# A change to a kernel

A Trainium2 kernel in raw Bass. Each change is traced through the code before it is run; then its result is given, and at the end why.

## The inputs

From the reference program:

~~~python
kernel_name = 'mk_conv_attn_hybrid_d4_conv_nchw128_r4_6cc230'
~~~

The reference program's inputs, by name, type and shape:

~~~text
x: float32 [32, 32, 16, 16]
L0_conv_g: float32 [32]
L0_conv_w_qkv: float32 [384, 32]
L0_conv_mem_kv: float32 [2, 4, 32, 4]
L0_conv_w_out: float32 [32, 128]
L0_conv_b_out: float32 [32]
L1_conv_weight_comp: float32 [32, 169]
L1_conv_kpe: float32 [1, 1, 51, 51]
L2_attn_v_matrix: float32 [4, 8, 1, 32, 32]
L2_attn_q_matrix: float32 [4, 8, 1, 32, 32]
L2_ffn_router_w: float32 [32, 8]
L2_ffn_router_b: float32 [8]
L2_ffn_expert_w: float32 [8, 32, 32]
L2_ffn_expert_b: float32 [8, 32]
L3_attn_Wq: float32 [32, 32]
L3_attn_bq: float32 [32]
L3_attn_Wk: float32 [32, 32]
L3_attn_bk: float32 [32]
L3_attn_Wv: float32 [32, 32]
L3_attn_bv: float32 [32]
L3_attn_Wu: float32 [32, 64]
L3_attn_bu: float32 [64]
L3_attn_pos_w: float32 [1023]
L3_attn_ln_gamma: float32 [64]
L3_attn_ln_beta: float32 [64]
L3_attn_Wf: float32 [64, 32]
L3_attn_bf: float32 [32]
L3_ffn_ffn_w1: float32 [33, 19, 32, 128]
L3_ffn_ffn_b1: float32 [33, 19, 128]
L3_ffn_ffn_w2: float32 [33, 19, 128, 32]
L3_ffn_ffn_b2: float32 [33, 19, 32]
L3_ffn_wq: float32 [33, 19, 32, 32]
L3_ffn_wk: float32 [33, 19, 32, 32]
L3_ffn_wv: float32 [33, 19, 32, 32]
L3_ffn_wo: float32 [33, 19, 32, 32]
L3_ffn_attn_mask: bool [33, 19]
L3_ffn_ffn_mask: bool [33, 19]
~~~

## The kernel

This version passes the check below. Parts that the changes do not touch are left out, as marked.

~~~python
# ... lines 1 to 4 stand in the diff
BF16 = mybir.dt.bfloat16
I32 = mybir.dt.int32
ALU = mybir.AluOpType
ACT = mybir.ActivationFunctionType
AXX = mybir.AxisListType.X
B, C, H, W = 32, 32, 16, 16
N = H * W
J, G = 4, 8
S = N // 128
COLS = G * N
CH = 512
NCH = COLS // CH
HEADS, DH = 4, 32
MEM = 4
KS, CONV_P = 51, 13
R = H - 1
# ... lines 21 to 23 left out
LAYERS, ZHEADS = 4, 8
# ... lines 25 to 30 stand in the diff
def normalise_tokens(nc, m, sem, name, parts, outs, eps, mean_w, gamma=None):
    n = len(parts)
    mean_ready = sem(name + "_mean_ready")
    centred = sem(name + "_centred")
    squared = sem(name + "_squared")
# ... lines 36 to 41 stand in the diff
    def ch(t, k):
        return t[:, k * CH:(k + 1) * CH]
    with nc.Block() as block:
        @block.tensor
        def _(pe):
            for k in range(NCH):
                for i in range(n):
                    mm = pe.matmul(ps[:, k, :], mean_w[:, :], ch(parts[i], k), start=(i == 0), stop=(i == n - 1))
# ... lines 50 to 84 stand in the diff
    inv = sem(name + "_inv")
    done = sem(name + "_done")
    with nc.Block() as block:
# ... lines 88 to 93 stand in the diff
                dve.bn_aggr(m.bag[:, 2 * g:2 * g + 2], m.bst[:, 6 * g:6 * g + 6]).then_inc(moments, 1)
            dve.wait_ge(std, 1)
            dve.reciprocal(m.inv8[:, :], m.std8[:, :]).then_inc(inv, 1)
            dve.wait_ge(inv, 1)
            for g in range(G):
                c = slice(g * N, (g + 1) * N)
                dve.tensor_scalar(dst[:, c], src[:, c], m.bag[:, 2 * g:2 * g + 1], m.inv8[:, g:g + 1],
                                  ALU.subtract, ALU.mult).then_inc(done, 1)
        @block.scalar
# ... lines 103 to 108 stand in the diff
    ek, ekt, vt, qt, qf = m.r0, m.r1, m.r2, m.r3, m.r0
    xn = m.tmpA
    squared = sem("la_squared")
# ... lines 112 to 117 stand in the diff
    knegmax_ready = sem("la_knegmax_ready")
# ... lines 119 to 154 left out
    with nc.Block() as block:
        @block.tensor
# ... lines 157 to 164 stand in the diff
                j, g = unit(u)
                rows = slice(32 * j, 32 * j + 32)
# ... lines 167 to 177 left out
            def transposes(w):
                p, u = divmod(w, UN)
                j, g = unit(u)
                if p == 0:
# ... lines 182 to 184 left out
                    src, ready = ek, kt_ready
# ... lines 186 to 240 left out
        def _(dve):
# ... lines 242 to 260 stand in the diff
                j, g = unit(u)
# ... lines 262 to 269 left out
            dve.tensor_tensor(m.em[:, :].rearrange("p (b m) -> p b m", m=MEM),
                              m.memk[:, None, :].broadcast_to([128, B, MEM]),
                              m.knegmax[:, :, None].broadcast_to([128, B, MEM]), ALU.add).then_inc(memshift_done, 1)
# ... lines 273 to 314 left out
            dve.tensor_tensor(m.w2[:, :, :], ps[:, 4:6, :].rearrange("p a (b c) -> p (a b) c", c=C),
                              m.ksum[:, :, None].broadcast_to([128, B, C]), ALU.mult).then_inc(w2_scaled, 1)
            for k in range(NCH):
                c = slice(k * CH, (k + 1) * CH)
                dve.wait_ge(out_ready, k + 1)
                dve.scalar_tensor_tensor(m.x[:, c], ps[:, k, :], m.bout[:, 0:1], m.x[:, c],
                                         ALU.add, ALU.add).then_inc(added, 1)
        @block.scalar
        def _(act):
# ... lines 324 to 332 stand in the diff
                ready, dst, done = (kt_ready, ekt, kt_copied) if p == 0 else (qt_ready, qf, qt_copied)
# ... lines 334 to 348 left out
            for u in range(UN):
# ... lines 350 to 354 left out
                if u == 6:
                    act.wait_ge(memt_ready, 1)
                    act.activation(m.emt[:, :], ps[:, 4, 0:128], ACT.Copy).then_inc(memt_copied, 1)
# ... lines 358 to 366 left out
        @block.gpsimd
# ... lines 368 to 374 stand in the diff
    yt_ready = sem("cv_zt_ready")
    yt_copied = sem("cv_zt_copied")
    classes = sem("cv_classes")
    stored = sem("cv_stored")
    loaded = sem("cv_loaded")
    t_ready = sem("cv_t_ready")
    t_copied_a = sem("cv_t_copied_a")
# ... lines 382 to 387 stand in the diff
    out_loaded = sem("cv_out_loaded")
    added = sem("cv_added")
    NT = H * S
    with nc.Block() as block:
        @block.sync
        def _(sp):
            sp.wait_ge(classes, CLASSES)
            sp.dma_start(m.scratch_w, m.wclass[:, :, :]).then_inc(stored, 16)
            sp.wait_ge(stored, 16)
            for half, dst in enumerate((m.bl, m.br)):
                for q in range(8):
# ... lines 399 to 404 stand in the diff
                    dst = m.scratch_x.rearrange("b (ci cc) n -> cc b ci n", cc=4)[cc]
                    sp.dma_start(dst[:, 4 * h:4 * h + 4, :], m.co[32 * cc:32 * cc + 32, 4 * h:4 * h + 4, :])\
                        .then_inc(out_stored, 16)
            sp.wait_ge(out_stored, 8 * 16)
# ... lines 409 to 412 left out
        def _(pool):
            wc = m.wcomp[:, :].rearrange("c (a b) -> c a b", a=CONV_P)
            for q, (lo, hi) in enumerate(CLASS_SPANS):
                n = hi - lo + 1
                pool.tensor_copy(m.wclass[:, :, R - hi:R - lo + 1],
                                 wc[:, CLASS0:CLASS0 + CLASSES, CLASS0 + q:CLASS0 + q + 1]
                                 .broadcast_to([C, CLASSES, n])).then_inc(classes, 1)
        @block.tensor
        def _(pe):
            for q in range(NCH):
                for i in range(4):
# ... lines 424 to 432 stand in the diff
                if w < 4:
# ... lines 434 to 436 left out
                onehot, weights = ((m.ol, m.bl), (m.orr, m.br))[s]
                pe.matmul(ps[:, w % 4, :], onehot[:, (R - y) * W:(R - y + 8) * W],
# ... lines 439 to 446 stand in the diff
                    for s in range(S):
# ... lines 448 to 453 left out
        def _(act):
# ... lines 455 to 459 left out
            for w in range(0, NT, 2):
                y, s = divmod(w, S)
                act.wait_ge(t_ready, w + 1)
                act.activation(T[:, s, y, :], ps[:, w % 4, :], ACT.Copy).then_inc(t_copied_a, 1)
            for ci in range(C // 4):
                act.wait_ge(out_ready, ci + 1)
                act.activation(m.co[:, ci, :], ps[:, (4 + ci) % 8, 0:N],
# ... lines 467 to 479 stand in the diff
                dve.tensor_tensor(m.x[:, c], m.x[:, c], m.tmpB[:, c], ALU.add).then_inc(added, 1)
def linear_transformer(nc, m, sem):
    ps = m.ps
# ... lines 483 to 613 left out
    ps = m.ps
# ... lines 615 to 671 left out
            def step(ins):
                nonlocal n
                ins.then_inc(steps, 1)
                n += 1
                dve.wait_ge(steps, n)
# ... lines 677 to 723 left out
        def _(act):
            act.wait_ge(steps, 16)
            act.activation(m.lg[:, :], m.lg[:, :], ACT.Exp).then_inc(exp_done, 1)
            gt_ps = ps[:, 1:3, :].rearrange("p a n -> p (a n)").bitcast(BF16)
            for h in range(2):
                act.wait_ge(gt_ready, h + 1)
                act.activation(m.gt[:, h * 1024:(h + 1) * 1024], gt_ps[:, h * 1024:(h + 1) * 1024],
                               ACT.Copy).then_inc(gt_copied, 1)
        @block.gpsimd
        def _(pool):
            pool.memset(m.gparts[:, :, 3, :], 0.0).then_inc(parts_made, 1)
def squared_attention(nc, m, sem):
    ps = m.ps
# ... lines 737 to 746 left out
    sel_made = sem("sa_sel_made")
# ... lines 748 to 772 left out
    def diagonal(u):
        return m.att[:, u % SLOTS, :, :].rearrange("p k (d n) -> p k d n", n=128)[:, :, 0::2, :]
    with nc.Block() as block:
        @block.sync
        def _(sp):
            sp.dma_start(m.selqk32[:, :], m.d_selqk).then_inc(sel_loaded, 16)
            for x in range(2):
                for p in range(NPART):
                    if p == 0:
                        sp.wait_ge(cast_done, NCH * (x + 1))
                    else:
                        sp.wait_ge(split, NCH * (3 * x + 2) if p == 1 else 3 * NCH * (x + 1))
                    for j in range(J):
                        sp.dma_start(m.qkstack[32 * p:32 * p + 32, x, j, :],
                                     m.qkparts[32 * j:32 * j + 32, x, p, :]).then_inc(stacked, 16)
        @block.tensor
        def _(pe):
# ... lines 790 to 801 left out
            for g in range(G):
                for s in range(S):
                    mm = pe.matmul(ps[:, 4 + g // 2, (g % 2) * N:(g % 2) * N + N],
                                   vtok[:, (2 * g + s) * 128:(2 * g + s + 1) * 128], m.relt[:, s, :],
# ... lines 806 to 812 stand in the diff
                    pe.wait_ge(arranged[x], (w - 4) // 2 + 1)
                pe.matmul(ps[:, w % 4, :], m.selqk[0:32 * NPART, x, hp, :],
                          m.qkstack[0:32 * NPART, x, j, k * CH:(k + 1) * CH],
                          start=True, stop=True).then_inc(arranged_ready, 1)
            def scores(u):
# ... lines 818 to 824 left out
                for s in range(S):
                    for k in range(2):
                        rows = slice(64 * k, 64 * k + 64)
# ... lines 828 to 901 left out
        def _(act):
            for x in range(2):
                for k in range(NCH):
                    c = slice(k * CH, (k + 1) * CH)
                    act.wait_ge(projected, NCH * x + k + 1)
                    act.activation(exact[x][:, c], ps[:, NCH * x + k, :], ACT.Silu,
                                   bias=m.bqk[:, x:x + 1]).then_inc(silu_done, 1)
# ... lines 909 to 917 left out
            def silu(u):
# ... lines 919 to 921 left out
                act.activation(a, a, ACT.Silu, scale=1.0 / AHD).then_inc(act_done, 1)
# ... lines 923 to 928 left out
            silu(NU - 2)
# ... lines 930 to 935 stand in the diff
            pool.wait_ge(v_done, NCH)
# ... lines 937 to 941 left out
            for u in range(1, NU, 2):
                pool.wait_ge(causal_done, u + 1)
                pool.tensor_tensor(diagonal(u), diagonal(u), diagonal(u), ALU.mult).then_inc(diag_squared[1], 1)
    gamma = [(m.gam[:, i:i + 1], m.bet[:, i:i + 1]) for i in range(2)]
    normalise_tokens(nc, m, sem, "sa_norm", [m.sa, m.pa], [m.sa, m.pa], EPS_A, m.blkmean64, gamma)
# ... lines 947 to 953 left out
        def _(pe):
            for i in range(2):
                for k in range(NCH):
                    pe.matmul(ps[:, 4 * i + k, :], m.wubd[:, i, :], z[:, k * CH:(k + 1) * CH],
                              start=True, stop=True).then_inc(u_ready, 1)
            for k in range(NCH):
                pe.wait_ge(gated, NCH + k + 1)
                for i, part in enumerate((m.sa, m.pa)):
                    mm = pe.matmul(ps[:, k, :], m.wfbd[:, i, :], part[:, k * CH:(k + 1) * CH],
                                   start=(i == 0), stop=(i == 1))
                mm.then_inc(f_ready, 1)
# ... lines 965 to 981 left out
        def _(act):
            for k in range(NCH):
                act.wait_ge(f_ready, k + 1)
                act.activation(m.tmpB[:, k * CH:(k + 1) * CH], ps[:, k, :], ACT.Relu,
                               bias=m.bf[:, 0:1]).then_inc(relu_done, 1)
def routed_blocks(nc, m, sem):
    ps = m.ps
# ... lines 989 to 996 left out
    loaded = sem("rb_loaded")
# ... lines 998 to 1232 left out
                def step(ins):
                    nonlocal n
                    ins.then_inc(ctl, 1)
                    n += 1
                    dve.wait_ge(ctl, n)
# ... lines 1238 to 1326 left out
    with nc.Block() as block:
        @block.vector
        def _(dve):
            for k in range(NCH):
                c = slice(k * CH, (k + 1) * CH)
                dve.tensor_tensor(m.x[:, c], m.x[:, c], h[:, c], ALU.add).then_inc(added, 1)
        @block.sync
        def _(sp):
# ... lines 1335 to 1345 stand in the diff
    m.ps = ctx.enter_context(nc.psum_tensor("ps", [128, 8, CH], F32))
    R_ = sb("R", [128, 4 * B * N])
    P_ = sb("P", [128, 2 * COLS])
# ... lines 1349 to 1352 left out
    m.tmpB, m.rstd = Q_[:, 0:COLS], Q_[:, COLS:2 * COLS]
    def view(at, names, dims, dt=F32, base=R_):
        size = 1
        for d in dims:
            size *= d
        t = base[:, at:at + (size // 2 if dt == BF16 else size)]
        if dt != F32:
            t = t.bitcast(dt)
        if len(dims) == 1:
            return t
        letters = "abcde"[:len(dims)]
        kw = {letters[i]: dims[i] for i in range(1, len(dims))}
        return t.rearrange(f"p ({' '.join(letters)}) -> p {' '.join(letters)}", **kw)
    r = B * N
    m.r0, m.r1, m.r2, m.r3 = (view(i * r, "", [B, N]) for i in range(4))
    m.memv_b = view(0, "", [B, 128], base=P_)
    m.ct = view(0, "", [B, 128], base=Q_)
# ... lines 1370 to 1375 stand in the diff
    m.abd = view(at, "", [G, 128]); at += G * 128
    m.pmat = view(at, "", [G, ZHEADS * 32]); at += G * ZHEADS * 32
    m.amat = view(at, "", [G, 32]); at += G * 32
    m.wt = view(at, "", [G, 32]); at += G * 32
    m.rmat = view(at, "", [G, 32]); at += G * 32
    at = 3 * r + COLS + 1024
    m.ewbd = view(at, "", [E, 128])
    m.sele = view(3 * r + 4608 + COLS, "", [E, 128], BF16)
    at = 0
# ... lines 1385 to 1397 left out
    m.selqk = view(COLS, "", [2, 2, 128], BF16, base=P_)
    m.selqk32 = view(COLS + 256, "", [2 * 2 * 128], base=P_)[0:96]
    m.att = view(3 * r, "", [6, 2, 3 * 128])
    m.sa = view(3 * r + 3 * 1536, "", [COLS])
    m.pa = P_[:, 0:COLS]
# ... lines 1403 to 1434 stand in the diff
    m.std8 = sb("std8", [128, G])
    m.inv8 = sb("inv8", [128, G])
    m.kmax = sb("kmax", [128, B])
# ... lines 1438 to 1625 stand in the diff
        def stage(run, *args):
            sems = []
            with ExitStack() as own:
                def sem(name):
                    sems.append(own.enter_context(nc.semaphore(name)))
                    return sems[-1]
                run(nc, m, sem, *args)
                with nc.Block() as block:
                    @block.gpsimd
                    def _(pool):
                        for s in sems:
                            pool.sem_clear(s)
        place(nc, m, ctx)
        m.scratch_w = nc.dram_tensor("scratch_w", [C, CLASSES, 2 * R + 1], F32, kind="Internal").ap()
        m.scratch_x = nc.dram_tensor("scratch_x", [B, C, N], F32, kind="Internal").ap()
# ... lines 1641 to 1652 stand in the diff
        stage(mixture_of_experts)
# ... lines 1654 to 1657 left out
def constants():
# ... lines 1659 to 1672 left out
# ... lines 1673 to 1678 stand in the diff
# ... lines 1679 to 1685 left out
    for name, first, lo in (("ol", 0, -R), ("orr", 1, -R + 8)):
# ... lines 1687 to 1693 left out
def kernel(**inputs):
    import numpy as np
    import concourse.bacc as bacc
# ... lines 1697 to 1736 stand in the diff
    for k, v in arrays.items():
# ... lines 1738 to 1742 left out
~~~

## The check

Each version is built for the chip and then run in the instruction-level simulator with its race detector on. The run must end, and the outputs must be finite and agree with the reference within bounds. A version can fail by a data race, a semaphore race, a deadlock, NaN or inf, wrong values, a read of memory that it has not written, or a refusal by the build. The simulator fills memory that was never written with NaN and refuses most reads of bytes that still belong to an earlier tile. The race detector takes semaphore waits and drains, with what follows from them, as order. Queue order serves between TensorE's matmuls and transposes, except in the row-tile case below; on another engine it does not order a compute instruction's write after an earlier compute instruction's read, whatever the distance. It also counts as data races, when nothing orders them, two engines on one PSUM bank and 32-partition quadrant, reads included; two matmuls from different row tiles of one tiling mode into one bank and quadrant; and two Pool instructions in which different Q7 cores both read or both write the same 16 partitions, the cores being counted from each operand's start partition. A wait on an engine's compute instruction covers its earlier compute instructions. Most reads of SBUF or PSUM bytes last written under another tensor's name are refused, padding included.

## Change 1, to the kernel above

~~~diff
--- before.py
+++ after.py
@@ -1,4 +1,5 @@
 import concourse.bass as bass
+import numpy as np
 from concourse import mybir
 from contextlib import ExitStack
 F32 = mybir.dt.float32
@@ -25,6 +26,8 @@
 E = 8
 AH, AHD = 4, 8
 NB, NOPS, HID = 33, 19, 128
+EARLY = 128 + 2 * 23 * W + 384 + C + MEM + 128 + B + 2 + CONV_P ** 2
+LASTING = 3 * 128 + AH * 32 + 32 + E + J + B + E + 2 * C + 9 + 7 * 128 + J * E + NOPS + NB
 EPS_GN, EPS_T, EPS_A = 1e-5, 1e-5, 1e-3
 class Mem:
     pass
@@ -36,6 +39,7 @@
     var_ready = sem(name + "_var_ready")
     std_ready = sem(name + "_std_ready")
     inverted = sem(name + "_inverted")
+    spread = sem(name + "_spread")
     scaled = sem(name + "_scaled")
     ps = m.ps
     sq = [m.tmpA, m.tmpB]
@@ -50,35 +54,45 @@
                 mm.then_inc(mean_ready, 1)
             for k in range(NCH):
                 pe.wait_ge(squared, n * (k + 1))
-                for i in range(n):
-                    mm = pe.matmul(ps[:, NCH + k, :], mean_w[:, :], ch(sq[i], k), start=(i == 0), stop=(i == n - 1))
-                mm.then_inc(var_ready, 1)
+                for g in (2 * k, 2 * k + 1):
+                    for i in range(n):
+                        mm = pe.matmul(ps[0:B, NCH, 0:N], m.gather[:, g, :], sq[i][:, g * N:(g + 1) * N],
+                                       start=(g == 0 and i == 0), stop=(g == G - 1 and i == n - 1))
+            mm.then_inc(var_ready, 1)
+            pe.wait_ge(inverted, 1)
+            for g in range(G):
+                pe.matmul(ps[:, g // 2, (g % 2) * N:(g % 2) * N + N], m.scatter[:, g, :], m.rstd[0:B, 0:N],
+                          start=True, stop=True).then_inc(spread, 1)
         @block.vector
         def _(dve):
             for k in range(NCH):
                 dve.wait_ge(mean_ready, k + 1)
                 for i in range(n):
                     dve.tensor_tensor(ch(outs[i], k), ch(parts[i], k), ps[:, k, :], ALU.subtract).then_inc(centred, 1)
-            for k in range(NCH):
-                dve.wait_ge(std_ready, k + 1)
-                dve.reciprocal(m.rstd[:, k * CH:(k + 1) * CH], ps[:, k, :]).then_inc(inverted, 1)
-                dve.wait_ge(inverted, k + 1)
+            dve.wait_ge(std_ready, 1)
+            dve.reciprocal(m.rstd[0:B, 0:N], m.rstd[0:B, N:2 * N]).then_inc(inverted, 1)
+            for k in range(NCH):
+                dve.wait_ge(spread, 2 * (k + 1))
                 for i in range(n):
                     o = ch(outs[i], k)
-                    dve.tensor_tensor(o, o, m.rstd[:, k * CH:(k + 1) * CH], ALU.mult).then_inc(scaled, 1)
-                    if gamma:
-                        dve.wait_ge(scaled, 2 * (n * k + i) + 1)
-                        dve.tensor_scalar(o, o, gamma[i][0], gamma[i][1], ALU.mult, ALU.add).then_inc(scaled, 1)
+                    dve.tensor_tensor(o, o, ps[:, k, :], ALU.mult).then_inc(scaled, 1)
         @block.scalar
         def _(act):
             for k in range(NCH):
                 for i in range(n):
                     act.wait_ge(centred, n * k + i + 1)
                     act.activation(ch(sq[i], k), ch(outs[i], k), ACT.Square).then_inc(squared, 1)
-            for k in range(NCH):
-                act.wait_ge(var_ready, k + 1)
-                act.activation(ps[:, k, :], ps[:, NCH + k, :], ACT.Sqrt, bias=eps).then_inc(std_ready, 1)
-def instance_norm(nc, m, sem, name, src, dst):
+            act.wait_ge(var_ready, 1)
+            act.activation(m.rstd[0:B, N:2 * N], ps[0:B, NCH, 0:N], ACT.Sqrt, bias=eps,
+                           scale=1.0 / (C * n)).then_inc(std_ready, 1)
+            if gamma:
+                for k in range(NCH):
+                    for i in range(n):
+                        o = ch(outs[i], k)
+                        act.wait_ge(scaled, n * k + i + 1)
+                        act.activation(o, o, ACT.Identity, bias=gamma[i][1], scale=gamma[i][0])\
+                            .then_inc(centred, 1)
+def instance_norm(nc, m, sem, name, src, dst, src_loaded, beside):
     stats = sem(name + "_stats")
     moments = sem(name + "_moments")
     std = sem(name + "_std")
@@ -88,6 +102,8 @@
         @block.vector
         def _(dve):
             for g in range(G):
+                if src_loaded and g % 2 == 0:
+                    dve.wait_ge(src_loaded, 16 * (g // 2 + 1))
                 dve.bn_stats(m.bst[:, 6 * g:6 * g + 6], src[:, g * N:(g + 1) * N]).then_inc(stats, 1)
             for g in range(G):
                 dve.wait_ge(stats, g + 1)
@@ -103,6 +119,9 @@
         def _(act):
             act.wait_ge(moments, G)
             act.activation(m.std8[:, :], m.bag[:, 1:2 * G:2], ACT.Sqrt, bias=m.eps[:, 0:1]).then_inc(std, 1)
+        @block.sync
+        def _(sp):
+            beside(sp)
 def linear_attention(nc, m, sem):
     ps = m.ps
     UN = G // 2 * J
@@ -112,6 +131,7 @@
     norm2_ready = sem("la_norm2_ready")
     norm_ready = sem("la_norm_ready")
     inv_ready = sem("la_inv_ready")
+    spread = sem("la_spread")
     xn_ready = sem("la_xn_ready")
     proj_ready = sem("la_proj_ready")
     kmax_ready = sem("la_kmax_ready")
@@ -157,8 +177,14 @@
         def _(pe):
             for k in range(NCH):
                 pe.wait_ge(squared, k + 1)
-                pe.matmul(ps[:, 4 + k, :], m.blkone[:, :], m.tmpB[:, k * CH:(k + 1) * CH],
-                          start=True, stop=True).then_inc(norm2_ready, 1)
+                for g in (2 * k, 2 * k + 1):
+                    mm = pe.matmul(ps[0:B, 4, 0:N], m.gather[:, g, :], m.tmpB[:, g * N:(g + 1) * N],
+                                   start=(g == 0), stop=(g == G - 1))
+            mm.then_inc(norm2_ready, 1)
+            pe.wait_ge(inv_ready, 2)
+            for g in range(G):
+                pe.matmul(ps[:, g // 2, (g % 2) * N:(g % 2) * N + N], m.scatter[:, g, :], m.rstd[0:B, 0:N],
+                          start=True, stop=True).then_inc(spread, 1)
             pe.wait_ge(xn_ready, NCH)
             def project(w):
                 p, u = divmod(w, UN)
@@ -242,19 +268,15 @@
             own = sem("la_dve")
             dve.tensor_reduce(m.small[:, 0:1], m.memk[:, :], AXX, ALU.max).then_inc(memmax_ready, 1)
             dve.tensor_scalar(m.gs[:, :], m.gcol[:, :], float(C) ** 0.5, None, ALU.mult).then_inc(own, 1)
+            dve.wait_ge(norm_ready, 1)
+            dve.tensor_scalar(m.rstd[0:B, N:2 * N], m.rstd[0:B, N:2 * N], 1e-12, None, ALU.max).then_inc(inv_ready, 1)
+            dve.wait_ge(inv_ready, 1)
+            dve.reciprocal(m.rstd[0:B, 0:N], m.rstd[0:B, N:2 * N]).then_inc(inv_ready, 1)
+            dve.wait_ge(own, 1)
             for k in range(NCH):
                 c = slice(k * CH, (k + 1) * CH)
-                dve.wait_ge(norm_ready, k + 1)
-                dve.tensor_scalar(m.rstd[:, c], ps[:, k, :], 1e-12, None, ALU.max).then_inc(inv_ready, 1)
-            for k in range(NCH):
-                c = slice(k * CH, (k + 1) * CH)
-                dve.wait_ge(inv_ready, NCH + k if k else NCH)
-                dve.reciprocal(m.rstd[:, c], m.rstd[:, c]).then_inc(inv_ready, 1)
-            dve.wait_ge(own, 1)
-            for k in range(NCH):
-                c = slice(k * CH, (k + 1) * CH)
-                dve.wait_ge(inv_ready, NCH + k + 1)
-                dve.scalar_tensor_tensor(xn[:, c], m.z[:, c], m.gs[:, 0:1], m.rstd[:, c],
+                dve.wait_ge(spread, 2 * (k + 1))
+                dve.scalar_tensor_tensor(xn[:, c], m.z[:, c], m.gs[:, 0:1], ps[:, k, :],
                                          ALU.mult, ALU.mult).then_inc(xn_ready, 1)
             dve.wait_ge(memmax_ready, 1)
             for u in range(UN):
@@ -324,9 +346,8 @@
             for k in range(NCH):
                 c = slice(k * CH, (k + 1) * CH)
                 act.activation(m.tmpB[:, c], m.z[:, c], ACT.Square).then_inc(squared, 1)
-            for k in range(NCH):
-                act.wait_ge(norm2_ready, k + 1)
-                act.activation(ps[:, k, :], ps[:, 4 + k, :], ACT.Sqrt).then_inc(norm_ready, 1)
+            act.wait_ge(norm2_ready, 1)
+            act.activation(m.rstd[0:B, N:2 * N], ps[0:B, 4, 0:N], ACT.Sqrt).then_inc(norm_ready, 1)
             def copy_transposed(p, u):
                 j, g = unit(u)
                 b = j * G + g
@@ -368,7 +389,7 @@
         def _(pool):
             pool.tensor_tensor(m.memv_b[:, :, :], m.memv[:, None, :].broadcast_to([128, B, 128]),
                                m.memmask[:, :, None].broadcast_to([128, B, 128]), ALU.mult).then_inc(memv_masked, 1)
-def peripheral_convolution(nc, m, sem):
+def peripheral_convolution(nc, m, sem, d):
     ps = m.ps
     zt = m.tmpA
     T = m.big
@@ -382,6 +403,8 @@
     t_copied_v = sem("cv_t_copied_v")
     turned = sem("cv_turned")
     turned_copied = sem("cv_turned_copied")
+    made = sem("cv_made")
+    rel_loaded = sem("cv_rel_loaded")
     out_ready = sem("cv_out_ready")
     out_copied = sem("cv_out_copied")
     out_stored = sem("cv_out_stored")
@@ -399,6 +422,11 @@
                     src = bass.AP(tensor=m.scratch_w.tensor, offset=m.scratch_w.offset + (q + half) * (2 * R + 1),
                                   ap=[[1, W], [CLASSES * (2 * R + 1), C], [1, W]])
                     sp.dma_start(dst[16 * q:16 * q + 16, :, :], src).then_inc(loaded, 16)
+            sp.wait_ge(turned_copied, 1)
+            last = d.pos_w.shape[0] - 1
+            for s in range(S):
+                sp.dma_start(m.relt[:, s, :], toeplitz_rows(d.pos_w, last - (N - 1) - 128 * s - 127, 1,
+                                                            (128, [[1, N]]))).then_inc(rel_loaded, 16)
             for h in range(2):
                 sp.wait_ge(out_copied, 4 * (h + 1))
                 for cc in range(4):
@@ -424,9 +452,8 @@
                     t = 4 * q + i
                     mm = pe.transpose(ps[:, q, i * 128:(i + 1) * 128], m.z[:, t * 128:(t + 1) * 128], m.ident[:, :])
                 mm.then_inc(yt_ready, 1)
-            for i, t in enumerate((m.kmat_rev, m.relt)):
-                pe.matmul(ps[:, 4 + i, :], m.exchange[:, :], t[:, :, :].rearrange("p s n -> p (s n)"),
-                          start=True, stop=True).then_inc(turned, 1)
+            pe.matmul(ps[:, 4, :], m.exchange[:, :], m.kmat_rev[:, :, :].rearrange("p s n -> p (s n)"),
+                      start=True, stop=True).then_inc(turned, 1)
             pe.wait_ge(loaded, 16 * 16)
             for w in range(NT):
                 y, s = divmod(w, S)
@@ -439,8 +466,12 @@
                           weights[:, :, :].rearrange("p c x -> p (c x)"), start=True, stop=True).then_inc(t_ready, 1)
             pe.wait_ge(t_copied_a, NT // 2)
             pe.wait_ge(t_copied_v, NT // 2)
-            pe.wait_ge(turned_copied, 2)
+            pe.wait_ge(rel_loaded, 16 * S)
+            pe.matmul(ps[:, 5, :], m.exchange[:, :], m.relt[:, :, :].rearrange("p s n -> p (s n)"),
+                      start=True, stop=True).then_inc(turned, 1)
             for ci in range(C // 4):
+                if ci == 1:
+                    pe.wait_ge(turned_copied, 2)
                 for cc in range(4):
                     c = 4 * ci + cc
                     o = ps[32 * cc:32 * cc + 32, (4 + ci) % 8, 0:N]
@@ -467,13 +498,15 @@
                                ACT.Copy).then_inc(out_copied, 1)
         @block.vector
         def _(dve):
-            for i, t in enumerate((m.kmat, m.relt)):
-                dve.wait_ge(turned, i + 1)
-                dve.tensor_copy(t[:, :, :].rearrange("p s n -> p (s n)"), ps[:, 4 + i, :]).then_inc(turned_copied, 1)
+            dve.wait_ge(turned, 1)
+            dve.tensor_copy(m.kmat[:, :, :].rearrange("p s n -> p (s n)"), ps[:, 4, :]).then_inc(turned_copied, 1)
             for w in range(1, NT, 2):
                 y, s = divmod(w, S)
                 dve.wait_ge(t_ready, w + 1)
                 dve.tensor_copy(T[:, s, y, :], ps[:, w % 4, :]).then_inc(t_copied_v, 1)
+            dve.wait_ge(turned, 2)
+            dve.tensor_copy(m.relt[:, :, :].rearrange("p s n -> p (s n)"), ps[:, 5, :]).then_inc(turned_copied, 1)
+            prepare(dve, m, made)
             dve.wait_ge(out_loaded, 16 * J)
             for k in range(NCH):
                 c = slice(k * CH, (k + 1) * CH)
@@ -806,7 +839,7 @@
                                    start=(s == 0), stop=(s == S - 1))
                 if g % 2:
                     mm.then_inc(pos_ready, 1)
-            pe.wait_ge(sel_made, 1)
+            pe.wait_ge(sel_made, 2)
             pe.wait_ge(stacked, 16 * 2 * NPART * J)
             for w, (k, j, hp, x) in enumerate(arrangement):
                 if w >= 4:
@@ -930,6 +963,7 @@
             silu(NU - 1)
         @block.gpsimd
         def _(pool):
+            pool.memset(m.mparts[:, :, 3, :], 0.0).then_inc(sel_made, 1)
             pool.wait_ge(sel_loaded, 16)
             pool.tensor_copy(m.selqk[0:32 * NPART, :, :, :].rearrange("p x a b -> p (x a b)"),
                              m.selqk32[:, :]).then_inc(sel_made, 1)
@@ -1335,11 +1369,9 @@
             stored = sem("rb_stored")
             for k in range(NCH):
                 sp.wait_ge(added, k + 1)
-                for j in range(J):
-                    sp.dma_start(m.d_out.rearrange("(g j) c n -> j c g n", j=J)[j, :, 2 * k:2 * k + 2, :],
-                                 m.x[32 * j:32 * j + 32, k * CH:(k + 1) * CH].rearrange("c (g n) -> c g n", g=2))\
-                        .then_inc(stored, 16)
-            sp.wait_ge(stored, 16 * J * NCH)
+                sp.dma_start(m.d_out.rearrange("(g j) c n -> (j c) g n", j=J)[:, 2 * k:2 * k + 2, :],
+                             m.x[:, k * CH:(k + 1) * CH].rearrange("p (g n) -> p g n", g=2)).then_inc(stored, 16)
+            sp.wait_ge(stored, 16 * NCH)
 def place(nc, m, ctx):
     def sb(name, shape, dt=F32):
         return ctx.enter_context(nc.sbuf_tensor(name, shape, dt))
@@ -1370,6 +1402,7 @@
     m.big = view(0, "", [S, H, CH])
     m.co = view(3 * r + 4608, "", [C // 4, N])
     at = 2 * r
+    m.qv = view(at, "", [LAYERS * ZHEADS * (128 + 32)])
     m.qbd = view(at, "", [LAYERS, ZHEADS, 128]); at += LAYERS * ZHEADS * 128
     m.vt4 = view(at, "", [LAYERS * ZHEADS * 32]); at += LAYERS * ZHEADS * 32
     m.gbd = view(at, "", [G, 128]); at += G * 128
@@ -1403,32 +1436,33 @@
     m.h = view(0, "", [COLS])
     m.ex = view(COLS, "", [3, 4 * N])
     m.z1 = view(COLS + 12 * N, "", [6, CH])
-    m.ident = sb("ident", [128, 128])
-    m.exchange = sb("exchange", [128, 128])
+    def packed(t, dims_of):
+        out, at = [], 0
+        for dims in dims_of:
+            out.append(view(at, "", dims, base=t))
+            at += int(np.prod(dims))
+        assert at == t.shape[1]
+        return out
+    m.early = sb("early", [128, EARLY])
+    (m.exchange, m.ol, m.orr, m.wqkv, m.wo, m.memk, m.memv, m.memmask, m.gcol, m.bout, wcomp) = packed(
+        m.early, [[128], [23 * W], [23 * W], [384], [C], [MEM], [128], [B], [1], [1], [CONV_P * CONV_P]])
+    m.wcomp = wcomp[0:C]
+    m.lasting = sb("lasting", [128, LASTING])
+    (m.ident, m.blkone, m.causal, m.headmask, m.ident32, m.rank, m.jmask, m.self32, m.rb, m.ebrep, m.bv, m.gam,
+     m.bet, m.bu, m.bf, m.bqk, m.wqkbd, m.wvbd, m.rwbd, m.wubd, m.wfbd, revop, revstep) = packed(
+        m.lasting, [[128], [128], [128], [AH, 32], [32], [E], [J], [B], [E], [C], [C], [2], [2], [2], [1], [2],
+                    [2, 128], [128], [J * E], [2, 128], [2, 128], [NOPS], [NB]])
+    m.revop, m.revstep = revop[0:1], revstep[0:1]
+    m.gather = sb("gather", [128, G, B])
+    m.scatter = sb("scatter", [B, G, 128])
     m.identb = sb("identb", [128, 128], BF16)
-    m.blkone = sb("blkone", [128, 128])
     m.blkmean = sb("blkmean", [128, 128])
     m.blkmean64 = sb("blkmean64", [128, 128])
-    m.causal = sb("causal", [128, 128])
-    m.memmask = sb("memmask", [128, B])
-    m.ident32 = sb("ident32", [128, 32])
-    m.ol = sb("ol", [128, 23 * W])
-    m.orr = sb("orr", [128, 23 * W])
-    m.headmask = sb("headmask", [128, AH, 32])
-    m.rank = sb("rank", [128, E])
-    m.jmask = sb("jmask", [128, J])
     m.selb = sb("selb", [128, B], BF16)
-    m.self32 = sb("self32", [128, B])
-    m.sele32 = view(6 * COLS, "", [E, 128])
+    m.sele32 = view(3 * r + 7168, "", [E, 128])
     m.ones32 = sb("ones32", [128, 32])
     m.eps = sb("eps", [128, 2])
-    m.wqkv = sb("wqkv", [128, 384])
-    m.wo = sb("wo", [128, C])
-    m.memk = sb("memk", [128, MEM])
-    m.memv = sb("memv", [128, 128])
-    m.gcol = sb("gcol", [128, 1])
     m.gs = sb("gs", [128, 1])
-    m.bout = sb("bout", [128, 1])
     m.small = sb("small", [128, 4])
     m.bst = sb("bst", [128, 6 * G])
     m.bag = sb("bag", [128, 2 * G])
@@ -1438,188 +1472,108 @@
     m.knegmax = sb("knegmax", [128, B])
     m.ksum = sb("ksum", [128, B])
     m.memsum = sb("memsum", [128, B])
-    m.em = sb("em", [128, 128])
-    m.emt = sb("emt", [128, 128])
+    m.em = m.blkmean
+    m.emt = m.blkmean64
     m.qmax, m.qsum, m.qinv = (m.z[:, i * 256:(i + 1) * 256] for i in range(3))
     m.w2 = view(0, "", [B, C], base=P_)
-    m.wcomp = sb("wcomp", [C, CONV_P * CONV_P])
     m.wclass = view(COLS, "", [CLASSES, 2 * R + 1], base=P_)[0:C]
     m.bl = view(0, "", [C, W], base=P_)
     m.br = view(CH, "", [C, W], base=P_)
     m.kmat = view(2 * CH, "", [S, N], base=P_)
-    m.kmat_rev = view(COLS + CH, "", [S, N], base=P_)
-    m.rwbd = sb("rwbd", [128, J * E])
-    m.rb = sb("rb", [128, E])
-    m.ebrep = sb("ebrep", [128, C])
     m.ebpart = sb("ebpart", [128, 3, C], BF16)
     m.ebbd = sb("ebbd", [128, 3, 128], BF16)
-    m.wqkbd = sb("wqkbd", [128, 2, 128])
-    m.wvbd = sb("wvbd", [128, 128])
-    m.bqk = sb("bqk", [128, 2])
-    m.bv = sb("bv", [128, C])
-    m.wubd = sb("wubd", [128, 2, 128])
-    m.bu = sb("bu", [128, 2])
-    m.gam = sb("gam", [128, 2])
-    m.bet = sb("bet", [128, 2])
-    m.wfbd = sb("wfbd", [128, 2, 128])
-    m.bf = sb("bf", [128, 1])
     m.relt = sb("relt", [128, S, N])
+    m.kmat_rev = m.relt
     m.wsm = view(COLS + 12 * N + 6 * CH + 2 * N + 1280, "", [4, 128])[0:C]
-    m.w1 = sb("w1", [128, HID])
-    m.w2f = sb("w2f", [128, C])
+    m.w1 = view(0, "", [HID], base=m.early)
+    m.w2f = view(128, "", [C], base=m.early)
     m.b1 = sb("b1", [128, 1])
     m.b2 = sb("b2", [128, 1])
     m.sabd = view(COLS + 12 * N + 6 * CH + 2 * N + 1024, "", [128])
     m.vobd = view(COLS + 12 * N + 6 * CH + 2 * N + 1152, "", [128])
-    m.mx = sb("mx", [128, G, J, S])
-    m.negmx = sb("negmx", [128, S, B])
-    m.mparts = sb("mparts", [128, S, 4, B], BF16)
-    m.mt = sb("mt", [128, S * 128], BF16)
+    m.mx = view(160, "", [G, J, S], base=m.early)
+    m.negmx = view(224, "", [S, B], base=m.early)
+    m.mparts = view(288, "", [S, 4, B], BF16, base=m.early)
+    m.mt = view(416, "", [S * 128], BF16, base=m.early)
     m.rd = view(COLS + 12 * N + 6 * CH, "", [2, N])
     m.hcol = sb("hcol", [C, 1])
     m.state = sb("state", [1, 4], I32)
     m.crow = sb("crow", [1, NOPS])
     m.ckey = sb("ckey", [1, NOPS])
     m.cone = sb("cone", [1, NOPS])
-    m.revop = sb("revop", [1, NOPS])
-    m.revstep = sb("revstep", [1, NB])
     m.code = sb("code", [1, NB])
     m.cand = sb("cand", [1, NB])
     m.codes = view(COLS + 1024, "", [NB, NOPS], base=P_)[0:1]
     m.cprod = view(COLS + 12 * N + 6 * CH + 2 * N, "", [NB, NOPS])[0:1]
-    m.masks = view(5 * COLS, "", [2, NB * NOPS], I32)[0:1]
+    m.masks = view(3 * r + 1792, "", [2, NB * NOPS], I32)[0:1]
+    m.maskf = view(2 * r + 5120, "", [NB * NOPS])[0:1]
     m.csc = sb("csc", [1, 8])
     m.lim = sb("lim", [1, 1])
+def toeplitz_rows(tensor_ap, first, row_step, dims):
+    return bass.AP(tensor=tensor_ap.tensor, offset=tensor_ap.offset + first, ap=[[row_step, dims[0]]] + dims[1])
 def load_first(nc, m, sem, d):
-    zeroed = sem("ld_zeroed")
-    loaded = sem("ld_loaded")
-    made = sem("ld_made")
-    zero = [m.wvbd, m.rwbd]
-    n_zero = len(zero) + 4
-    plain = [(m.ident, d.ident), (m.blkone, d.blkone), (m.causal, d.causal), (m.memmask, d.memmask),
-             (m.ident32, d.ident32), (m.exchange, d.exchange), (m.ol, d.ol), (m.orr, d.orr), (m.rank, d.rank), (m.jmask, d.jmask),
-             (m.self32, d.selb), (m.headmask, d.headmask), (m.revop, d.revop),
-             (m.revstep, d.revstep), (m.wo, d.w_out_t), (m.memk, d.mem_k),
-             (m.wcomp, d.weight_comp)]
-    def whole(t):
-        return t[tuple(slice(None) for _ in t.shape)]
-    rows = []
-    for j in range(J):
-        p = slice(32 * j, 32 * j + 32)
-        rows += [(m.x[p, :].rearrange("c (g n) -> c g n", g=G), d.x.rearrange("(g j) c n -> j c g n", j=J)[j]),
-                 (m.wqkv[p, :], d.w_qkv_t), (m.gcol[p, :], d.g), (m.bout[p, :], d.b_out),
-                 (m.gam[p, :], d.ln_gamma), (m.bet[p, :], d.ln_beta), (m.bqk[p, :], d.bqk), (m.bu[p, :], d.bu), (m.bf[p, :], d.bf)]
-    rows += [(m.memv[:, :], d.mem_v[None, :, :].broadcast_to([B, MEM, 128])),
-             (m.rb[:, :], d.rb.broadcast_to([128, E])), (m.bv[:, :], d.bv.broadcast_to([128, C])),
-             (m.ebrep[:, :], d.eb[None, :, :].broadcast_to([128 // E, E, C]))]
-    blocks = []
-    for j in range(J):
-        p, c = slice(32 * j, 32 * j + 32), slice(32 * j, 32 * j + 32)
-        blocks += [(m.wvbd[p, c], d.wv), (m.rwbd[p, E * j:E * j + E], d.router_w)]
-        for i in range(2):
-            blocks += [(m.wubd[p, i, c], d.wu[:, 32 * i:32 * i + 32]), (m.wfbd[p, i, c], d.wf[32 * i:32 * i + 32, :])]
-        blocks += [(m.wqkbd[p, 0, c], d.wq), (m.wqkbd[p, 1, c], d.wk)]
-    last = d.pos_w.shape[0] - 1
-    for s in range(S):
-        src = bass.AP(tensor=d.pos_w.tensor, offset=d.pos_w.offset + last - (N - 1) - 128 * s - 127,
-                      ap=[[1, 128], [1, N]])
-        rows.append((m.relt[:, s, :], src))
+    x_loaded = sem("ld_x_loaded")
+    set_up = sem("ld_set_up")
     with nc.Block() as block:
         @block.sync
         def _(sp):
-            for dst, src in rows:
-                sp.dma_start(dst, src).then_inc(loaded, 16)
-            sp.wait_ge(zeroed, n_zero)
-            for dst, src in blocks[0::2]:
-                sp.dma_start(dst, src).then_inc(loaded, 16)
-            sp.wait_ge(loaded, 16 * (len(rows) + len(plain) + len(blocks)))
+            src = d.x.rearrange("(g j) c n -> (j c) g n", j=J)
+            for k in range(NCH):
+                sp.dma_start(m.x[:, k * CH:(k + 1) * CH].rearrange("p (g n) -> p g n", g=2),
+                             src[:, 2 * k:2 * k + 2, :]).then_inc(x_loaded, 16)
+            for s in range(S):
+                for y in range(H // S):
+                    first = KS // 2 - R
+                    src = toeplitz_rows(d.kpe, (first + y + (S - 1 - s) * (H // S)) * KS + first, 1,
+                                        (W, [[KS, H], [1, W]]))
+                    sp.dma_start(m.kmat_rev[16 * y:16 * y + 16, s, :].rearrange("p (y x) -> p y x", y=H),
+                                 src).then_inc(m.loaded_kpe, 16)
         @block.scalar
         def _(act):
-            for dst, src in plain:
-                act.dma_start(whole(dst), src).then_inc(loaded, 16)
-            act.wait_ge(zeroed, n_zero)
-            for dst, src in blocks[1::2]:
-                act.dma_start(dst, src).then_inc(loaded, 16)
+            act.dma_start(m.gather[:, :, :], d.gather).then_inc(m.loaded, 16)
+            act.dma_start(m.scatter[:, :, :], d.scatter).then_inc(m.loaded, 16)
+            act.dma_start(m.early[:, :], d.early).then_inc(m.loaded, 16)
+            act.dma_start(m.lasting[:, :], d.lasting).then_inc(m.loaded, 16)
         @block.gpsimd
         def _(pool):
-            for t in zero:
-                pool.memset(t[:, :], 0.0).then_inc(zeroed, 1)
-            pool.memset(m.wqkbd[:, :, :], 0.0).then_inc(zeroed, 1)
-            pool.memset(m.wubd[:, :, :], 0.0).then_inc(zeroed, 1)
-            pool.memset(m.wfbd[:, :, :], 0.0).then_inc(zeroed, 1)
-            pool.memset(m.mparts[:, :, 3, :], 0.0).then_inc(zeroed, 1)
-        @block.vector
-        def _(dve):
-            n = 0
-            def step(ins):
-                nonlocal n
-                ins.then_inc(made, 1)
-                n += 1
-                dve.wait_ge(made, n)
-            dve.memset(m.eps[:, 0:1], EPS_GN).then_inc(made, 1)
-            dve.memset(m.eps[:, 1:2], EPS_A).then_inc(made, 1)
-            dve.memset(m.ones32[:, :], 1.0).then_inc(made, 1)
-            dve.memset(m.lim[:, :], 64.0).then_inc(made, 1)
-            n = 4
-            dve.wait_ge(loaded, 16 * (len(rows) + len(plain) + len(blocks)))
-            step(dve.tensor_copy(m.identb[:, :], m.ident[:, :]))
-            step(dve.tensor_copy(m.selb[:, :], m.self32[:, :]))
-            step(dve.tensor_scalar(m.blkmean[:, :], m.blkone[:, :], 1.0 / C, None, ALU.mult))
-            step(dve.tensor_scalar(m.blkmean64[:, :], m.blkone[:, :], 0.5 / C, None, ALU.mult))
-            for i in range(3):
-                step(dve.tensor_copy(m.ebpart[:, i, :], m.ebrep[:, :]))
-                step(dve.tensor_tensor(m.ebrep[:, :], m.ebrep[:, :], m.ebpart[:, i, :], ALU.subtract))
-                step(dve.tensor_tensor(m.ebbd[:, i, :].rearrange("p (j c) -> p j c", j=J),
-                                       m.ebpart[:, i, None, :].broadcast_to([128, J, C]),
-                                       m.jmask[:, :, None].broadcast_to([128, J, C]), ALU.mult))
+            pool.memset(m.ones32[:, :], 1.0).then_inc(set_up, 1)
+            pool.memset(m.lim[:, :], 64.0).then_inc(set_up, 1)
+            pool.memset(m.eps[:, 0:1], EPS_GN).then_inc(set_up, 1)
+            pool.memset(m.eps[:, 1:2], EPS_A).then_inc(set_up, 1)
+    instance_norm(nc, m, sem, "gn0", m.x, m.z, x_loaded, lambda sp: sp.wait_ge(m.loaded, 16 * 4))
 def load_second(nc, m, sem, d):
-    zeroed = sem("l2_zeroed")
-    loaded = sem("l2_loaded")
-    made = sem("l2_made")
-    copies = [(m.sele32[:, :, :], d.sele), (m.masks[0:1, 0, :], d.attn_mask), (m.masks[0:1, 1, :], d.ffn_mask)]
-    copies += [(m.vt4[32 * j:32 * j + 32, :].rearrange("d (l i) -> d l i", i=32), d.v_t) for j in range(J)]
-    for j in range(J):
-        p, c = slice(32 * j, 32 * j + 32), slice(32 * j, 32 * j + 32)
-        copies += [(m.qbd[p, :, :, c].rearrange("p l h c -> p (l h) c"), d.q_t), (m.ewbd[p, :, c], d.ew)]
-        copies.append((m.wt[p, :, :], d.ident32[0:32, None, :].broadcast_to([32, G, 32])))
-    for s in range(S):
-        for y in range(H // S):
-            first = KS // 2 - R
-            src = bass.AP(tensor=d.kpe.tensor,
-                          offset=d.kpe.offset + (first + y + (S - 1 - s) * (H // S)) * KS + first,
-                          ap=[[1, W], [KS, H], [1, W]])
-            copies.append((m.kmat_rev[16 * y:16 * y + 16, s, :].rearrange("p (y x) -> p y x", y=H), src))
-    with nc.Block() as block:
-        @block.gpsimd
-        def _(pool):
-            pool.memset(m.qbd[:, :, :, :], 0.0).then_inc(zeroed, 1)
-            pool.memset(m.ewbd[:, :, :], 0.0).then_inc(zeroed, 1)
-        @block.sync
-        def _(sp):
-            sp.wait_ge(zeroed, 2)
-            for dst, src in copies[0::2]:
-                sp.dma_start(dst, src).then_inc(loaded, 16)
-            sp.wait_ge(loaded, 16 * len(copies))
-        @block.scalar
-        def _(act):
-            act.wait_ge(zeroed, 2)
-            for dst, src in copies[1::2]:
-                act.dma_start(dst, src).then_inc(loaded, 16)
-        @block.vector
-        def _(dve):
-            n = 0
-            def step(ins):
-                nonlocal n
-                ins.then_inc(made, 1)
-                n += 1
-                dve.wait_ge(made, n)
-            dve.wait_ge(loaded, 16 * len(copies))
-            step(dve.tensor_copy(m.sele[:, :, :], m.sele32[:, :, :]))
-            cd = m.codes[:, :, :].rearrange("a s o -> a (s o)")
-            step(dve.tensor_copy(cd, m.masks[:, 1, :]))
-            step(dve.tensor_tensor(cd, cd, cd, ALU.add))
-            step(dve.tensor_copy(m.cprod[:, :, :].rearrange("a s o -> a (s o)"), m.masks[:, 0, :]))
-            step(dve.tensor_tensor(cd, cd, m.cprod[:, :, :].rearrange("a s o -> a (s o)"), ALU.add))
+    def start(sp):
+        sp.dma_start(m.qv[:, :], d.qv).then_inc(m.loaded, 16)
+        sp.dma_start(m.ewbd[:, :, :], d.ewbd).then_inc(m.loaded, 16)
+        sp.dma_start(m.sele32[:, :, :], d.sele).then_inc(m.loaded, 16)
+        sp.dma_start(m.masks[:, :, :], d.masks).then_inc(m.loaded, 16)
+        sp.wait_ge(m.loaded_kpe, 16 * S * (H // S))
+    instance_norm(nc, m, sem, "gn1", m.x, m.z, None, start)
+def prepare(dve, m, made):
+    n = 0
+    def step(ins):
+        nonlocal n
+        ins.then_inc(made, 1)
+        n += 1
+        dve.wait_ge(made, n)
+    dve.wait_ge(m.loaded, 16 * 8)
+    step(dve.tensor_copy(m.identb[:, :], m.ident[:, :]))
+    step(dve.tensor_copy(m.selb[:, :], m.self32[:, :]))
+    step(dve.tensor_scalar(m.blkmean[:, :], m.blkone[:, :], 1.0 / C, None, ALU.mult))
+    step(dve.tensor_scalar(m.blkmean64[:, :], m.blkone[:, :], 0.5 / C, None, ALU.mult))
+    for i in range(3):
+        step(dve.tensor_copy(m.ebpart[:, i, :], m.ebrep[:, :]))
+        step(dve.tensor_tensor(m.ebrep[:, :], m.ebrep[:, :], m.ebpart[:, i, :], ALU.subtract))
+        step(dve.tensor_tensor(m.ebbd[:, i, :].rearrange("p (j c) -> p j c", j=J),
+                               m.ebpart[:, i, None, :].broadcast_to([128, J, C]),
+                               m.jmask[:, :, None].broadcast_to([128, J, C]), ALU.mult))
+    step(dve.tensor_copy(m.sele[:, :, :], m.sele32[:, :, :]))
+    step(dve.tensor_copy(m.wt[:, :, :], m.ident32[:, None, :].broadcast_to([128, G, 32])))
+    cd = m.codes[:, :, :].rearrange("a s o -> a (s o)")
+    step(dve.tensor_copy(cd, m.masks[:, 1, :]))
+    step(dve.tensor_tensor(cd, cd, cd, ALU.add))
+    step(dve.tensor_copy(m.maskf[:, :], m.masks[:, 0, :]))
+    step(dve.tensor_tensor(cd, cd, m.maskf[:, :], ALU.add))
 def conv_attn_hybrid(nc, d):
     m = Mem()
     with ExitStack() as ctx:
@@ -1641,12 +1595,12 @@
         m.d_out = d.out
         m.d_selqk = d.selqk
         m.d_small, m.d_w1, m.d_w2, m.d_b1, m.d_b2 = d.small4, d.w1, d.w2, d.b1, d.b2
+        m.loaded = ctx.enter_context(nc.semaphore("loaded"))
+        m.loaded_kpe = ctx.enter_context(nc.semaphore("loaded_kpe"))
         stage(load_first, d)
-        stage(instance_norm, "gn0", m.x, m.z)
         stage(linear_attention)
         stage(load_second, d)
-        stage(instance_norm, "gn1", m.x, m.z)
-        stage(peripheral_convolution)
+        stage(peripheral_convolution, d)
         stage(normalise_tokens, "ln1", [m.x], [m.z], EPS_T, m.blkmean)
         stage(linear_transformer)
         stage(normalise_tokens, "ln2", [m.x], [m.z], EPS_T, m.blkmean)
@@ -1673,6 +1627,10 @@
     out["jmask"] = (live[:, None] & (j[:, None] == np.arange(J))).astype(f)
     out["sele"] = (live[:, None, None] & (e[:, None, None] == np.arange(E)[None, :, None])
                    & (j[:, None, None] == p // C)).astype(f)
+    b = np.arange(B)
+    own = (p[:, None] // C == b[None, :] % J)[:, None, :] & (b[None, None, :] // J == np.arange(G)[None, :, None])
+    out["gather"] = own.astype(f)
+    out["scatter"] = own.transpose(2, 1, 0).astype(f)
     out["selb"] = (live[:, None] & (p[:, None] % 32 == np.arange(B))).astype(f)
     out["headmask"] = np.broadcast_to(np.arange(32)[None, :] // AHD == np.arange(AH)[:, None],
                                       (128, AH, 32)).astype(f)
@@ -1697,40 +1655,53 @@
     from concourse.bass_utils import run_bass_kernel_spmd
     a = {k: np.asarray(v) for k, v in inputs.items()}
     f = "L3_ffn_"
+    def tile(t):
+        return np.tile(t, (J, 1))
+    def diagonal(t):
+        out = np.zeros((J, C, J, t.shape[1]), t.dtype)
+        for j in range(J):
+            out[j, :, j] = t
+        return out.reshape(128, -1)
+    def rows(t, n=128):
+        return np.repeat(t.reshape(1, -1), n, axis=0)
+    def below(t):
+        return np.concatenate([t, np.zeros((128 - t.shape[0], t.shape[1]), t.dtype)])
+    c = constants()
+    eb, ew = a["L2_ffn_expert_b"], a["L2_ffn_expert_w"]
+    wu, wf = a["L3_attn_Wu"], a["L3_attn_Wf"]
+    early = [c["exchange"], c["ol"], c["orr"], tile(a["L0_conv_w_qkv"].T), a["L0_conv_w_out"].T,
+             a["L0_conv_mem_kv"][0].reshape(HEADS * DH, MEM),
+             np.tile(a["L0_conv_mem_kv"][1].transpose(2, 0, 1).reshape(MEM, HEADS * DH), (B, 1)), c["memmask"],
+             tile(a["L0_conv_g"].reshape(C, 1)), tile(a["L0_conv_b_out"].reshape(C, 1)),
+             below(a["L1_conv_weight_comp"])]
+    lasting = [c["ident"], c["blkone"], c["causal"], c["headmask"].reshape(128, -1), c["ident32"], c["rank"],
+               c["jmask"], c["selb"], rows(a["L2_ffn_router_b"]), np.tile(eb, (128 // E, 1)), rows(a["L3_attn_bv"]),
+               tile(a["L3_attn_ln_gamma"].reshape(2, C).T), tile(a["L3_attn_ln_beta"].reshape(2, C).T),
+               tile(a["L3_attn_bu"].reshape(2, C).T), tile(a["L3_attn_bf"].reshape(C, 1)),
+               tile(np.stack([a["L3_attn_bq"], a["L3_attn_bk"]], axis=1)),
+               diagonal(a["L3_attn_Wq"]), diagonal(a["L3_attn_Wk"]), diagonal(a["L3_attn_Wv"]),
+               diagonal(a["L2_ffn_router_w"]), diagonal(wu[:, :C]), diagonal(wu[:, C:]), diagonal(wf[:C]),
+               diagonal(wf[C:]), rows(c["revop"]), rows(c["revstep"])]
+    z_mats = [a["L2_attn_" + n].reshape(LAYERS * ZHEADS, 32, 32).transpose(0, 2, 1)
+              for n in ("q_matrix", "v_matrix")]
     arrays = {
         "x": a["x"].reshape(B, C, N),
-        "g": a["L0_conv_g"].reshape(C, 1),
-        "w_qkv_t": a["L0_conv_w_qkv"].T,
-        "mem_k": a["L0_conv_mem_kv"][0].reshape(HEADS * DH, MEM),
-        "mem_v": a["L0_conv_mem_kv"][1].transpose(2, 0, 1).reshape(MEM, HEADS * DH),
-        "w_out_t": a["L0_conv_w_out"].T,
-        "b_out": a["L0_conv_b_out"].reshape(C, 1),
-        "weight_comp": a["L1_conv_weight_comp"],
+        "early": np.concatenate(early, axis=1),
+        "lasting": np.concatenate(lasting, axis=1),
+        "gather": c["gather"], "scatter": c["scatter"], "sele": c["sele"], "selqk": c["selqk"],
         "kpe": a["L1_conv_kpe"].reshape(KS, KS)[::-1, ::-1],
-        "v_t": a["L2_attn_v_matrix"].reshape(LAYERS * ZHEADS, 32, 32).transpose(2, 0, 1),
-        "q_t": a["L2_attn_q_matrix"].reshape(LAYERS * ZHEADS, 32, 32).transpose(2, 0, 1),
-        "router_w": a["L2_ffn_router_w"],
-        "rb": a["L2_ffn_router_b"].reshape(1, E),
-        "ew": a["L2_ffn_expert_w"].transpose(1, 0, 2),
-        "eb": a["L2_ffn_expert_b"],
-        "wq": a["L3_attn_Wq"], "wk": a["L3_attn_Wk"],
-        "bqk": np.stack([a["L3_attn_bq"], a["L3_attn_bk"]], axis=1),
-        "wv": a["L3_attn_Wv"], "bv": a["L3_attn_bv"].reshape(1, C),
-        "wu": a["L3_attn_Wu"], "bu": a["L3_attn_bu"].reshape(2, C).T,
         "pos_w": a["L3_attn_pos_w"][::-1],
-        "ln_gamma": a["L3_attn_ln_gamma"].reshape(2, C).T,
-        "ln_beta": a["L3_attn_ln_beta"].reshape(2, C).T,
-        "wf": a["L3_attn_Wf"], "bf": a["L3_attn_bf"].reshape(C, 1),
+        "qv": np.concatenate([diagonal(t) for t in z_mats[0]]
+                             + [tile(z_mats[1].transpose(1, 0, 2).reshape(32, -1))], axis=1),
+        "ewbd": np.stack([diagonal(t) for t in ew], axis=1),
+        "masks": np.stack([a[f + "attn_mask"], a[f + "ffn_mask"]]).astype(np.int32).reshape(1, 2, NB * NOPS),
         "small4": np.concatenate([a[f + "wq"].swapaxes(2, 3), a[f + "wk"].swapaxes(2, 3),
                                   a[f + "wv"].swapaxes(2, 3), a[f + "wo"]], axis=3).reshape(NB * NOPS, C, 4 * C),
         "w1": a[f + "ffn_w1"].reshape(NB * NOPS, C, HID),
         "w2": a[f + "ffn_w2"].reshape(NB * NOPS, HID, C),
         "b1": a[f + "ffn_b1"].reshape(NB * NOPS, HID, 1),
         "b2": a[f + "ffn_b2"].reshape(NB * NOPS, C, 1),
-        "attn_mask": a[f + "attn_mask"].astype(np.int32).reshape(1, NB * NOPS),
-        "ffn_mask": a[f + "ffn_mask"].astype(np.int32).reshape(1, NB * NOPS),
     }
-    arrays.update(constants())
     nc = bacc.Bacc("TRN2", target_bir_lowering=False, num_devices=1)
     d = Mem()
     arrays = {k: np.ascontiguousarray(v) for k, v in arrays.items()}
~~~

### Trace

**Step 1: hunks in order.**
- Imports and constants: `EARLY` and `LASTING` column counts.
- `normalise_tokens`: variance gathered into `ps[0:B, 4, 0:N]`, sqrt and reciprocal on 32 rows of `m.rstd`, spread back into banks 0-3, gamma moved to the scalar engine. Semaphore `spread` added.
- `instance_norm`: new arguments `src_loaded` and `beside`, with a sync program.
- `linear_attention`: same gather and scatter, `inv_ready` now reaching 2.
- Convolution: `relt` loaded midway, bank 5 turned late, `prepare` on the vector engine.
- `squared_attention`: `mparts` memset, `sel_made` 2.
- Output: one DMA per k.
- `place`: packed `early` and `lasting`, many aliases.
- Loads: rewritten around `m.loaded`, `m.loaded_kpe` and `x_loaded`.
- Stage list and host arrays.

**Step 2: packing.** `early` is 128+368+368+384+32+4+128+32+1+1+169 = 1615. `EARLY` is 128+736+384+32+4+128+32+2+169 = 1615. `lasting` is 384+128+32+8+4+32+8+32+32+32+9+896+32+19+33 = 1681. `LASTING` has the same terms, `2 * C` standing for `ebrep` and `bv`. The host lists follow the same order. For `qv`, each transposed matrix gives `t[d,i] = q[i,d]`, as the old `transpose(2, 0, 1)` did. `diagonal` places it on block (j, j). The values match.

**Step 3: normalisation.** `own` is one where p//32 equals b%4 and b//4 equals g, so the group from g=0 to g=7 leaves row b with the sum of its 32 channels. It starts at `g == 0 and i == 0` and stops at g=7, i=n-1. Scale `1.0 / (C * n)` precedes eps, which is correct for n=1 and n=2. Does a scatter overwrite a bank still being read? The tensor engine waits for `inverted`, which follows every centring read on the vector engine. Bank k is read only after `spread` reaches 2(k+1), with both halves written. All scatters use K=32 at partition 0, so one row tile. `centred` gains increments from the scalar engine only after that engine's last wait on it. The gamma wait `n * k + i + 1` runs 1..8 for n=2. Bias and scale are [128,1] operands, which the scalar engine accepts.

**Step 4: linear attention.** The clamp increments `inv_ready` to 1, the reciprocal to 2, and the tensor engine waits for 2. The `xn` operation takes one PSUM tensor and waits `spread` 2, 4, 6, 8. `em` and `emt` now use `blkmean` and `blkmean64`, which `prepare` writes only two stages later. Whether left-out lines read `identb` here is not shown; the visible transposes of that stage work on F32 views.

**Step 5: regions of R, r=8192.** `big` ends at 2r. `qv` covers 2r..2r+5120. `maskf` covers 2r+5120..2r+5747. `wt` is 2r+9472..9728, that is 3r+1280..1536. `rmat` ends at 3r+1792, `masks` at 3r+3046, below `ewbd` at 3r+3072..4096. `co` is 3r+4608..6656, `sele` 6656..7168 and `sele32` 7168..8192. These do not collide while the convolution runs.

**Step 6: the shared `relt` and `kmat_rev`.** Sixteen kpe DMAs give `loaded_kpe` 256, and `load_second` waits for exactly 256. The tensor engine reads the buffer, the vector engine copies bank 4, `turned_copied` becomes 1, and only then does sync overwrite `relt`. The tensor engine waits `rel_loaded` 32, both DMAs in full, and writes bank 5. The vector engine copies it, giving 2, and `if ci == 1` holds the next write of bank 5. Bank 4 at ci=0 is guarded because `t_copied_v` at 16 comes after the earlier bank 4 copy. No cycle: the copy of bank 5 needs only `turned` 2, and `t_copied_v` finishes before it.

**Step 7: `prepare`.** `m.loaded` receives 64 in the first stage and 64 in `load_second`. The waits are 64, before the second four are issued, and 128 for all. Neither is ambiguous. Each vector step waits for its predecessor.

**Step 8: late aliases.** `w1` 0..128, `w2f` 128..160, `mx` 160..224, `negmx` 224..288, `mparts` 288..416, `mt` 416..544 lie in `early`. The pool's memset and copy raise `sel_made` to 2 and the tensor engine waits for 2. The readers of `mparts` are in left-out lines. Some allocations are left out too, so the total SBUF size cannot be formed.

**Step 9: loading of x.** Sync issues four DMAs back to back, for k = 0..3, each `.then_inc(x_loaded, 16)`, with no wait between. The vector engine then runs `dve.wait_ge(src_loaded, 16 * (g // 2 + 1))`:
- g=0 waits 16 and reads columns 0..255, written by DMA 0.
- g=4 waits 48 and needs DMA 2.
- g=6 waits 64, which is the full total.

Does 16 mean DMA 0 landed? Each DMA has 128 partitions, hence 16 engines, each posting its own +1. The Trainium skill's page "DMA: Bandwidth & Descriptors" says that two DMAs in flight on one semaphore let a wait for 16(k+1) pass before DMA k has fully landed, and that completion is not in order per issuing engine. So increments of DMA 1 can meet the wait for 16.

Does the block boundary close this? The block of `load_first` has no wait on `x_loaded`, and a DMA's completion is not its issuing engine's. The only wait ahead of a full total, `sp.wait_ge(m.loaded, 16 * 4)`, is on sync, about other DMAs and beside the reads. Nothing closes it: waits at 16, 32 and 48 can be met by different increments.

**Step 10: remaining DMA waits.** `rel_loaded` 32, `loaded_kpe` 256, `m.loaded` 64 and 128 and the output's `16 * NCH` are all complete totals. The memsets under `set_up` are read, if at all, in later blocks, as with the unwaited last `added` of the convolution, and they are not DMAs. `x_loaded` is the only one of these waited at partial totals.

**Step 11: weighing.** Arithmetic, layout, bank order and host packing hold in the printed lines. The fault met first is the vector engine's first wait in `gn0`: one semaphore, four DMAs in flight, partial thresholds. It would be reported as a wait that different increments can meet, and the unordered read of x is its consequence. A pass remains possible if the detector orders DMAs of one queue. The forecast is a semaphore race.

Verdict before the run: it fails with a semaphore race (chance of passing: 40 in 100).

### Result

The version failed with a semaphore race.

~~~text
SemaphoreRace: DVE (I-102) waits for semaphore $102 ld_x_loaded >= 16, which can be met by SP (I-52) (incremented it to 16) and also by SP (I-55) (incremented it to 64): on hardware the wait may pass after either.
~~~

## Trying a fix

Step 9 found this fault. DVE I-102 is the wait for 16 at g=0, and SP I-52 and I-55, bringing `ld_x_loaded` to 16 and 64, fit DMAs 0 and 3. Each transfer needs its own semaphore; one wait for 64 would be safe but would end the chunked overlap.

~~~diff
--- before.py
+++ after.py
@@ -104,5 +104,5 @@
             for g in range(G):
                 if src_loaded and g % 2 == 0:
-                    dve.wait_ge(src_loaded, 16 * (g // 2 + 1))
+                    dve.wait_ge(src_loaded[g // 2], 16)
                 dve.bn_stats(m.bst[:, 6 * g:6 * g + 6], src[:, g * N:(g + 1) * N]).then_inc(stats, 1)
             for g in range(G):
@@ -1513,5 +1513,5 @@
     return bass.AP(tensor=tensor_ap.tensor, offset=tensor_ap.offset + first, ap=[[row_step, dims[0]]] + dims[1])
 def load_first(nc, m, sem, d):
-    x_loaded = sem("ld_x_loaded")
+    x_loaded = [sem(f"ld_x_loaded{k}") for k in range(NCH)]
     set_up = sem("ld_set_up")
     with nc.Block() as block:
@@ -1521,5 +1521,5 @@
             for k in range(NCH):
                 sp.dma_start(m.x[:, k * CH:(k + 1) * CH].rearrange("p (g n) -> p g n", g=2),
-                             src[:, 2 * k:2 * k + 2, :]).then_inc(x_loaded, 16)
+                             src[:, 2 * k:2 * k + 2, :]).then_inc(x_loaded[k], 16)
             for s in range(S):
                 for y in range(H // S):
~~~

Each of the four semaphores now receives 16 from one DMA only, so the wait before each pair of groups proves that its own chunk landed. All four are waited in full before the stage clears them, and `gn1` still passes None. Three more semaphores are a small risk. The larger risk is a fault hidden so far, in left-out readers of the aliased tensors. The other printed DMA waits take full totals, so a pass is more likely. Chance of passing: 72 in 100.

The patched version passed the check.

The pass confirms the fault and shows none behind it: left-out readers of the aliased tensors, which the forecast guessed at, did not fail the check. It does not test each hunk alone, and the patched version was not run on a chip. The patch cures the fault and gives up no overlap, only three more semaphores. No other printed DMA wait calls for the same mending.

## Why change 1 failed

The message reports that increments of two different DMAs can meet the wait for 16. The Trainium skill's page "DMA: Bandwidth & Descriptors" gives the reason: a DMA's 16 is made of separate engine completions. An increment left out of a wait's count of DMA completions is harmless only if ordered after the wait or after the counted ones, and those of the later DMAs are neither. The page reports stale partitions seen on trn2, so a chip can be harmed too. The earlier kernel was protected because `load_first` waited for the full total of `loaded` before its block ended.

The trace in hindsight. Step 9 decided it. It illustrated the race with DMA 1, while the message prints the increment that reached 64; the cause is the same.

Step 2 is false where it gives `lasting` as "= 1681"; its own terms do sum to that, but it counts one 32 too many among the small tiles. The views and `LASTING` both come to 1649, so its finding that they agree stands.

Step 11's doubt, "if the detector orders DMAs of one queue", is settled: it does not let that order serve the wait. Steps 4 and 8 left use of `identb`, the readers of `mparts` and the SBUF total open on left-out lines; the patched version's pass settles these for the check only.

To carry over. When one full wait on a load is split into partial waits so that compute can start early, check that each partial wait counts every DMA that may be in flight on its semaphore. A DMA may be left out of the count only if its increments are ordered after the wait, or after the increments that the wait counts.
